# Attention scores on the full 128×128 tensor array: widened query and key views, zeroed lower key partitions, and tensor-engine warm-up before the scores

A Trainium2 kernel in raw Bass, reviewed for correctness before it was run.

## The reference

~~~python
import numpy as np
import jax
import jax.numpy as jnp
def _softmax(x, axis=-1):
    return jax.nn.softmax(x, axis=axis)
def _gelu(x):
    return jax.nn.gelu(x, approximate=True)
def _silu(x):
    return jax.nn.silu(x)
def _sigmoid(x):
    return jax.nn.sigmoid(x)
def _layernorm(x, axis=-1, eps=1e-05):
    m = jnp.mean(x, axis=axis, keepdims=True)
    v = jnp.var(x, axis=axis, keepdims=True)
    return (x - m) / jnp.sqrt(v + eps)
def _scatter_add(tgt, idx, src, axis=0):
    return tgt.at[idx].add(src)
def _segment_sum(src, seg, n):
    return jax.ops.segment_sum(src, seg, n)
kernel_name = 'mk_vit_tower_cls_d1_tok_img256_r4_f965d7'
def setup_inputs(seed: int=0):
    np.random.seed(seed)
    _w = jnp.asarray
    def _rec_inputs():
        import jax
        import jax.numpy as jnp
        _rk = jax.random.key(seed)
        x = -0.000596345 + 1.00056 * jax.random.normal(jax.random.fold_in(_rk, 1), (32, 64, 64, 3), jnp.float32)
        cls_tok = 0.02 * jax.random.normal(jax.random.fold_in(_rk, 5), (1, 1, 64), jnp.float32)
        return (x, cls_tok)
    x, cls_tok = _rec_inputs()
    def _L0_tok_setup():
        import jax, jax.numpy as jnp
        import numpy as np
        M1 = 20
        M2 = 20
        def _spectral_conv(x, w):
            B, Cin, H, W = x.shape
            x_ft = jnp.fft.rfft2(x, norm='ortho')
            out = jnp.einsum('bixy,ioxy->boxy', x_ft[:, :, :M1, :M2], w.astype(x_ft.dtype))
            out_ft = jnp.zeros((B, w.shape[1], H, W // 2 + 1), dtype=x_ft.dtype)
            out_ft = out_ft.at[:, :, :M1, :M2].set(out)
            return jnp.fft.irfft2(out_ft, s=(H, W), norm='ortho')
        def _gelu(x):
            return jax.nn.gelu(x, approximate=False)
        key = jax.random.key(seed)
        ks = jax.random.split(key, 16)
        B, H, W, width = (16, 64, 64, 32)
        scale = 1.0 / (width * width)
        d = {}
        d['coords'] = jax.random.normal(ks[0], (B, H, W, 3), dtype=jnp.float32)
        d['fc0_w'] = jax.random.normal(ks[1], (3, width), dtype=jnp.float32) * 0.1
        d['fc0_b'] = jnp.zeros((width,), dtype=jnp.float32)
        for i in range(4):
            d[f'sw{i}'] = scale * jax.random.normal(ks[2 + i], (width, width, M1, M2), dtype=jnp.float32)
            d[f'cw{i}'] = jax.random.normal(ks[6 + i], (width, width), dtype=jnp.float32) * 0.1
            d[f'cb{i}'] = jnp.zeros((width,), dtype=jnp.float32)
        d['fc1_w'] = jax.random.normal(ks[10], (width, 64), dtype=jnp.float32) * 0.1
        d['fc1_b'] = jnp.zeros((64,), dtype=jnp.float32)
        d['fc2_w'] = jax.random.normal(ks[11], (64, 1), dtype=jnp.float32) * 0.1
        d['fc2_b'] = jnp.zeros((1,), dtype=jnp.float32)
        return d
    _L0_tok_all = _L0_tok_setup()
    _L0_tok_in = {k: v for k, v in _L0_tok_all.items() if k in ('fc0_w', 'fc0_b', 'sw0', 'cw0', 'cb0', 'sw1', 'cw1', 'cb1', 'sw2', 'cw2', 'cb2', 'sw3', 'cw3', 'cb3', 'fc1_w', 'fc1_b', 'fc2_w', 'fc2_b')}
    del _L0_tok_all
    def _L0_attn_setup():
        import jax, jax.numpy as jnp
        import numpy as np
        import math
        RADIUS = 32
        NUM_HEADS = 8
        B, L, DIM = (2, 2048, 64)
        key = jax.random.key(seed)
        k1, k2, k3, k4, k5 = jax.random.split(key, 5)
        s_in = 1.0 / math.sqrt(DIM)
        return {'x': jax.random.normal(k1, (B, L, DIM), dtype=jnp.float32), 'w_qkv': jax.random.normal(k2, (DIM, 3 * DIM), dtype=jnp.float32) * s_in, 'b_qkv': jax.random.normal(k3, (3 * DIM,), dtype=jnp.float32) * 0.01, 'w_proj': jax.random.normal(k4, (DIM, DIM), dtype=jnp.float32) * s_in, 'b_proj': jax.random.normal(k5, (DIM,), dtype=jnp.float32) * 0.01}
    _L0_attn_all = _L0_attn_setup()
    _L0_attn_in = {k: v for k, v in _L0_attn_all.items() if k in ('w_qkv', 'b_qkv', 'w_proj', 'b_proj')}
    del _L0_attn_all
    def _L0_ffn_setup():
        import jax, jax.numpy as jnp
        import numpy as np
        TOP_K = 6
        LN_EPS = 1e-05
        key = jax.random.key(seed)
        ks = jax.random.split(key, 4)
        B, S, D, E = (2, 64, 64, 64)
        x = jax.random.normal(ks[0], (B, S, D), dtype=jnp.float32)
        gate_w = jax.random.normal(ks[1], (E, D), dtype=jnp.float32) * 0.02
        lattice_weights = jax.random.normal(ks[2], (E, D, D), dtype=jnp.float32) * 0.02
        out_w = jax.random.normal(ks[3], (D, D), dtype=jnp.float32) * 0.02
        out_b = jnp.zeros((D,), dtype=jnp.float32)
        ln_g = jnp.ones((D,), dtype=jnp.float32)
        ln_b = jnp.zeros((D,), dtype=jnp.float32)
        return {'x': x, 'gate_w': gate_w, 'lattice_weights': lattice_weights, 'out_w': out_w, 'out_b': out_b, 'ln_g': ln_g, 'ln_b': ln_b}
    _L0_ffn_all = _L0_ffn_setup()
    _L0_ffn_in = {k: v for k, v in _L0_ffn_all.items() if k in ('gate_w', 'lattice_weights', 'out_w', 'out_b', 'ln_g', 'ln_b')}
    del _L0_ffn_all
    return {'x': x, 'cls_tok': cls_tok, 'L0_tok_fc0_w': _L0_tok_in['fc0_w'], 'L0_tok_fc0_b': _L0_tok_in['fc0_b'], 'L0_tok_sw0': _L0_tok_in['sw0'], 'L0_tok_cw0': _L0_tok_in['cw0'], 'L0_tok_cb0': _L0_tok_in['cb0'], 'L0_tok_sw1': _L0_tok_in['sw1'], 'L0_tok_cw1': _L0_tok_in['cw1'], 'L0_tok_cb1': _L0_tok_in['cb1'], 'L0_tok_sw2': _L0_tok_in['sw2'], 'L0_tok_cw2': _L0_tok_in['cw2'], 'L0_tok_cb2': _L0_tok_in['cb2'], 'L0_tok_sw3': _L0_tok_in['sw3'], 'L0_tok_cw3': _L0_tok_in['cw3'], 'L0_tok_cb3': _L0_tok_in['cb3'], 'L0_tok_fc1_w': _L0_tok_in['fc1_w'], 'L0_tok_fc1_b': _L0_tok_in['fc1_b'], 'L0_tok_fc2_w': _L0_tok_in['fc2_w'], 'L0_tok_fc2_b': _L0_tok_in['fc2_b'], 'L0_attn_w_qkv': _L0_attn_in['w_qkv'], 'L0_attn_b_qkv': _L0_attn_in['b_qkv'], 'L0_attn_w_proj': _L0_attn_in['w_proj'], 'L0_attn_b_proj': _L0_attn_in['b_proj'], 'L0_ffn_gate_w': _L0_ffn_in['gate_w'], 'L0_ffn_lattice_weights': _L0_ffn_in['lattice_weights'], 'L0_ffn_out_w': _L0_ffn_in['out_w'], 'L0_ffn_out_b': _L0_ffn_in['out_b'], 'L0_ffn_ln_g': _L0_ffn_in['ln_g'], 'L0_ffn_ln_b': _L0_ffn_in['ln_b']}
def reference(x, cls_tok, L0_tok_fc0_w, L0_tok_fc0_b, L0_tok_sw0, L0_tok_cw0, L0_tok_cb0, L0_tok_sw1, L0_tok_cw1, L0_tok_cb1, L0_tok_sw2, L0_tok_cw2, L0_tok_cb2, L0_tok_sw3, L0_tok_cw3, L0_tok_cb3, L0_tok_fc1_w, L0_tok_fc1_b, L0_tok_fc2_w, L0_tok_fc2_b, L0_attn_w_qkv, L0_attn_b_qkv, L0_attn_w_proj, L0_attn_b_proj, L0_ffn_gate_w, L0_ffn_lattice_weights, L0_ffn_out_w, L0_ffn_out_b, L0_ffn_ln_g, L0_ffn_ln_b):
    import jax
    import jax.numpy as jnp
    def _L0_tok_ref(coords, fc0_w, fc0_b, sw0, cw0, cb0, sw1, cw1, cb1, sw2, cw2, cb2, sw3, cw3, cb3, fc1_w, fc1_b, fc2_w, fc2_b):
        import jax, jax.numpy as jnp
        import numpy as np
        M1 = 20
        M2 = 20
        def _spectral_conv(x, w):
            B, Cin, H, W = x.shape
            x_ft = jnp.fft.rfft2(x, norm='ortho')
            out = jnp.einsum('bixy,ioxy->boxy', x_ft[:, :, :M1, :M2], w.astype(x_ft.dtype))
            out_ft = jnp.zeros((B, w.shape[1], H, W // 2 + 1), dtype=x_ft.dtype)
            out_ft = out_ft.at[:, :, :M1, :M2].set(out)
            return jnp.fft.irfft2(out_ft, s=(H, W), norm='ortho')
        def _gelu(x):
            return jax.nn.gelu(x, approximate=False)
        x = coords @ fc0_w + fc0_b
        x = jnp.transpose(x, (0, 3, 1, 2))
        for sw, cw, cb in ((sw0, cw0, cb0), (sw1, cw1, cb1), (sw2, cw2, cb2), (sw3, cw3, cb3)):
            x1 = _spectral_conv(x, sw)
            x2 = jnp.einsum('bchw,oc->bohw', x, cw) + cb[None, :, None, None]
            x = _gelu(x1 + x2)
        x = jnp.transpose(x, (0, 2, 3, 1))
        x = _gelu(x @ fc1_w + fc1_b)
        return (x @ fc2_w + fc2_b)[..., 0]
    def _L0_attn_ref(x, w_qkv, b_qkv, w_proj, b_proj):
        import jax, jax.numpy as jnp
        import numpy as np
        import math
        RADIUS = 32
        NUM_HEADS = 8
        B, L, DIM = (2, 2048, 64)
        B, L, dim = x.shape
        H = NUM_HEADS
        hd = dim // H
        R = RADIUS
        W = 2 * R + 1
        scale = math.sqrt(hd)
        qkv = x @ w_qkv + b_qkv
        qkv = qkv.reshape(B, L, 3, H, hd)
        qkv = jnp.transpose(qkv, (2, 0, 3, 1, 4))
        q = qkv[0].reshape(B * H, L, hd)
        k = qkv[1].reshape(B * H, L, hd)
        v = qkv[2].reshape(B * H, L, hd)
        k_p = jnp.pad(k, ((0, 0), (R, R), (0, 0)))
        v_p = jnp.pad(v, ((0, 0), (R, R), (0, 0)))
        idx = jnp.arange(L)[:, None] + jnp.arange(W)[None, :]
        k_w = k_p[:, idx]
        v_w = v_p[:, idx]
        scores = jnp.einsum('bld,blwd->blw', q, k_w) / scale
        attn = jax.nn.softmax(scores, axis=-1)
        out = jnp.einsum('blw,blwd->bld', attn, v_w)
        out = out.reshape(B, H, L, hd)
        out = jnp.transpose(out, (0, 2, 1, 3)).reshape(B, L, dim)
        return out @ w_proj + b_proj
    def _L0_ffn_ref(x, gate_w, lattice_weights, out_w, out_b, ln_g, ln_b):
        import jax, jax.numpy as jnp
        import numpy as np
        TOP_K = 6
        LN_EPS = 1e-05
        logits = jnp.einsum('bsd,ed->bse', x, gate_w)
        top_logits, indices = jax.lax.top_k(logits, TOP_K)
        scores = jax.nn.softmax(top_logits, axis=-1)
        W_sel = lattice_weights[indices]
        xW = jnp.einsum('bsd,bskde->bske', x, W_sel)
        lattice_out = jnp.einsum('bske,bsk->bse', xW, scores)
        proj = jnp.einsum('bsd,ed->bse', lattice_out, out_w) + out_b
        h = x + proj
        mu = jnp.mean(h, axis=-1, keepdims=True)
        var = jnp.mean(jnp.square(h - mu), axis=-1, keepdims=True)
        return (h - mu) * jax.lax.rsqrt(var + LN_EPS) * ln_g + ln_b
    h = _L0_tok_ref(x, L0_tok_fc0_w, L0_tok_fc0_b, L0_tok_sw0, L0_tok_cw0, L0_tok_cb0, L0_tok_sw1, L0_tok_cw1, L0_tok_cb1, L0_tok_sw2, L0_tok_cw2, L0_tok_cb2, L0_tok_sw3, L0_tok_cw3, L0_tok_cb3, L0_tok_fc1_w, L0_tok_fc1_b, L0_tok_fc2_w, L0_tok_fc2_b)
    h = jnp.concatenate([jnp.broadcast_to(cls_tok, (h.shape[0], 1, h.shape[2])), h], axis=1)
    h = h + _L0_attn_ref(_layernorm(h, axis=-1), L0_attn_w_qkv, L0_attn_b_qkv, L0_attn_w_proj, L0_attn_b_proj)
    h = h + _L0_ffn_ref(_layernorm(h, axis=-1), L0_ffn_gate_w, L0_ffn_lattice_weights, L0_ffn_out_w, L0_ffn_out_b, L0_ffn_ln_g, L0_ffn_ln_b)
    return h
_drawn_inputs = setup_inputs
def setup_inputs(seed=0):
    import zlib
    import numpy as np
    out = dict(_drawn_inputs(seed))
    spreads = {'L0_tok_fc0_b': (0.0, 0.1),
     'L0_tok_cb0': (0.0, 0.1),
     'L0_tok_cb1': (0.0, 0.1),
     'L0_tok_cb2': (0.0, 0.1),
     'L0_tok_cb3': (0.0, 0.1),
     'L0_tok_fc1_b': (0.0, 0.1),
     'L0_ffn_out_b': (0.0, 0.1),
     'L0_ffn_ln_g': (1.0, 0.2),
     'L0_ffn_ln_b': (0.0, 0.1)}
    factors = {'L0_tok_sw0': 8.0,
     'L0_tok_sw1': 8.0,
     'L0_tok_sw2': 8.0,
     'L0_tok_sw3': 8.0,
     'L0_ffn_gate_w': 6.68,
     'L0_ffn_lattice_weights': 5.434,
     'L0_ffn_out_w': 5.365}
    for name, (base, spread) in spreads.items():
        noise = np.random.default_rng([zlib.crc32(name.encode()), seed]).standard_normal(out[name].shape)
        drawn = base * np.exp(spread * noise) if base else spread * noise
        out[name] = jnp.asarray(drawn.astype(out[name].dtype))
    for name, factor in factors.items():
        out[name] = (out[name] * factor).astype(out[name].dtype)
    return out
~~~

## The kernel before

This version passed the check below.

Parts that the change does not touch are left out, as marked.

~~~python
from contextlib import ExitStack
import concourse.bass as bass
from concourse import mybir
NIMG, GRID, CH, MODES, LAYERS = 32, 64, 32, 20, 4
FC = 64
RI = 2
B4 = 4
NG = 4
GIMG = B4 * NG
PASSES = NIMG // GIMG
PIX = GRID * GRID
BANK = 512
KYG = MODES // B4
KXD = MODES // B4
MIXB = KYG * KXD
KOUT = RI * MODES
Q = 32
OCT = 8
NOCT = GIMG // OCT
ROUNDS = GIMG // 2
SPW = KYG * KOUT
N_MIX = (MIXB + 3) // 4
SETS = 2
RING = 4
SLOT = [0, 1, 2, 3, 0]
PARTS = [(0, 3), (3, KYG)]
FB = 4
BIAS = CH
DH0 = CH + 1
EH0 = DH0 + KOUT
TABLE = EH0 + 4 * Q
TOK = GRID + 1
HEADS, HD = 8, 8
EXPERTS, TOPK = 64, 6
RADIUS = 32
EPS = 1e-5
NT = NIMG * TOK
BC = 4
NC = NIMG // BC
CT = BC * TOK
NZ = 5
ZT = NT // NZ
VH = HD + 1
LW = EXPERTS + 2
SENTINEL = -3.0e38
LB = 8
LK = NIMG // LB
PAIRS = EXPERTS // 2
PROJECT_AT = [(k + 2) * PAIRS + 8 + 2 * i for k in range(LK - 1) for i in range(LB // BC)]
ADD_AT = [n + 2 for n in PROJECT_AT]
CENTRE_AT = [(k + 2) * PAIRS + 14 for k in range(LK - 1)]
FINISH_AT = [(k + 2) * PAIRS + 20 for k in range(LK - 1)]
ZR = 6
LN_STEP = 13
SELECTED = EXPERTS // 8
LAG = 3
TAIL_LOADS = 13
CONST_LOADS = 8
F32, BF16 = mybir.dt.float32, mybir.dt.bfloat16
ALU = mybir.AluOpType
ACT = mybir.ActivationFunctionType
AX = mybir.AxisListType
# ... lines 63 to 84 left out
def vit_kernel(nc, coords_w, coords_c, expand0, fc0_t, tables, spec_w, fc1_w, fc1_b, fc2_w, fc2_b,
# ... lines 86 to 89 left out
    with ctx:
        def sb(name, shape, dt=F32):
            return ctx.enter_context(nc.sbuf_tensor(name, shape, dt))
        def sem(name):
            return ctx.enter_context(nc.semaphore(name))
        X = sb("X", [128, NG, B4, 4, 4, GRID])
        XC = sb("XC", [128, GIMG, 2, GRID])
        WORK = sb("WORK", [128, 2 * 5120])
        SPEC = sb("SPEC", [128, KYG, MODES, RI * GIMG])
        SW = sb("SW", [128, RING, B4, MODES * CH])
        MIXED = sb("MIXED", [128, MIXB * 128])
# ... lines 101 to 103 left out
        XP = work[:, 0:4096].rearrange("p (s h u c v) -> p s h u c v", s=4, h=2, c=CH, v=2)
        Z = work[:, 4096:8192].rearrange("p (s y c v) -> p s y c v", s=4, c=CH, v=2)
        G = work[:, 0:8192].rearrange("p (s b h o v) -> p s b h o v", s=2, b=B4, o=CH, v=2)
        MODE = spec_mem[:, 0:2 * MODES * 2 * CH].rearrange("p (s k y o) -> p s k y o", s=2, y=2, o=2 * CH)
        FH = work[:, 4096:8192].rearrange("p (r n) -> p r n", n=BANK)
        HO = work[:, 8192:10240].rearrange("p (a b) -> p a b", a=4)
        DW = sb("DW", [128, 2, 2 * Q])
        EW = sb("EW", [128, 3 * GRID])
        ident = sb("ident", [128, 128])
        TABLES = sb("TABLES", [128, LAYERS, TABLE])
        NOW = sb("NOW", [128, TABLE])
# ... lines 115 to 121 left out
        WQKV, WP = sb("WQKV", [GRID, 3 * GRID]), sb("WP", [GRID, GRID])
        BQK, BV, BP = sb("BQK", [GRID, 2]), sb("BV", [TOK, GRID]), sb("BP", [TOK, GRID])
        GATE, WO, OB = sb("GATE", [GRID, EXPERTS]), sb("WO", [128, GRID]), sb("OB", [TOK, GRID])
        LNG, LNB = sb("LNG", [TOK, GRID]), sb("LNB", [TOK, GRID])
        HM = sb("HM", [GRID, HEADS])
        OUTSIDE = sb("OUTSIDE", [TOK, TOK])
        BAND4 = sb("BAND4", [TOK, 4 * TOK])
        T1 = work[:, 0:5120].rearrange("p (s a b) -> p s a b", s=2, a=KOUT)
        TR = work[:, 5120:10240].rearrange("p (r a b c) -> p r a b c", r=2, a=B4, b=MODES)
        PSALL = ctx.enter_context(nc.psum_tensor("PSALL", [128, 8, BANK], F32))
        PS = [PSALL[:, i, :] for i in range(8)]
# ... lines 133 to 135 left out
        NF = GIMG * FB
# ... lines 137 to 142 left out
        stored = [Count(sem(f"spectrum_stored{i}"), 1, unit=16 * (b - a)) for i, (a, b) in enumerate(PARTS)]
        loaded_first = [Count(sem(f"first_modes_loaded{i}"), 1, unit=64) for i in range(len(PARTS))]
        loaded = [None] + [Count(sem(f"modes_loaded{g}"), 1, unit=64) for g in range(1, NG)]
        ih_full, g_ready = Count(sem("inverse_rows_full"), 2 * NG), Count(sem("inverse_rows_ready"), 4 * NG, credit=4)
        x_full, x_ready = Count(sem("x_full"), 4 * NG, credit=16), Count(sem("x_ready"), 4 * NG, credit=16)
        now_set = Count(sem("layer_tables_set"), 1)
        released = sem("tensor_released")
        c0_full, z0_ready = Count(sem("coords_columns_full"), 1), Count(sem("coords_rows_on_partitions"), NOCT)
        s0_full, s0_ready = Count(sem("coords_spectrum_full"), 1), Count(sem("coords_spectrum_ready"), 1)
        w0_full, w0_ready = Count(sem("fc0_pointwise_full"), 1), Count(sem("fc0_pointwise_ready"), 1)
        xw_in, xc_in = Count(sem("coords_pixels_loaded"), 1, unit=16), Count(sem("coords_loaded"), 1, unit=16)
        fc1_full, fc1_ready = Count(sem("fc1_full"), NF), Count(sem("fc1_ready"), NF)
        fc2_full, fc2_ready = Count(sem("fc2_full"), GIMG), Count(sem("fc2_ready"), GIMG)
        ho_out = Count(sem("hidden_stored"), NG, unit=128)
        COLUMN_COUNTS = [xp_ready, c_full, z_ready]
        LAYER_COUNTS = [sp_full, sp_ready, mix_full, mix_ready, piece_used, ih_full, g_ready, x_full, x_ready, now_set
                        ] + piece_in + stored + loaded_first + loaded[1:]
        PASS_COUNTS = [c0_full, z0_ready, s0_full, s0_ready, w0_full, w0_ready, xw_in, xc_in,
                       fc1_full, fc1_ready, fc2_full, fc2_ready, ho_out]
        arena = X[:].rearrange("p g b q c w -> p (g b q c w)")
        H = arena[0:TOK, 0:2048].rearrange("p (b d) -> p b d", b=NIMG)
        Y = arena[0:TOK, 2048:6144].rearrange("p (b t d) -> p b t d", b=NIMG, t=2)
        TMP = arena[0:TOK, 6144:8192].rearrange("p (b d) -> p b d", b=NIMG)
        YT = arena[:, 8192:8192 + NT]
        QT = arena[0:GRID, 10272:10272 + NT]
        KT = arena[0:GRID, 12352:12352 + NT]
        V = T1[0:TOK, 0].rearrange("p a b -> p (a b)")[:, 0:NIMG * HEADS * VH].rearrange("p (b h e) -> p b h e", b=NIMG, h=HEADS)
        O = T1[0:TOK, 1].rearrange("p a b -> p (a b)")[:, 0:2048].rearrange("p (b d) -> p b d", b=NIMG)
        modes_mem = TR.rearrange("p r a b c -> p (r a b c)")
        KM = modes_mem[0:GRID, 0:2 * HEADS * CT].rearrange("p (r h t) -> p r h t", r=2, h=HEADS)
        sw_mem = SW[:].rearrange("p a b c -> p (a b c)")
        HT = HEADS * TOK
        PR = sw_mem[0:TOK, 0:4 * HT].rearrange("p (r h t) -> p r h t", r=4, h=HEADS)
        PT = sw_mem[0:TOK, 4 * HT:6 * HT].rearrange("p (r h t) -> p r h t", r=2, h=HEADS)
        NV = TMP
        OT = MIXED[0:GRID, 0:2 * CT].rearrange("p (r t) -> p r t", r=2)
        LG = arena[0:TOK, 12352:12352 + NIMG * LW].rearrange("p (b e) -> p b e", b=NIMG)
        LR = MIXED[0:TOK, 0:NIMG * LW].rearrange("p (b e) -> p b e", b=NIMG)
        SC = arena[0:TOK, 10272:10272 + NIMG * EXPERTS].rearrange("p (b e) -> p b e", b=NIMG)
        SC2 = T1[0:TOK].rearrange("p s a b -> p (s a b)")[:, 0:2 * NIMG * EXPERTS].rearrange("p (b t e) -> p b t e", b=NIMG, t=2)
        ZX = modes_mem[:, NT:NT + ZR * ZT].rearrange("p (r t) -> p r t", r=ZR)
        LT = modes_mem[:, 0:NT]
        SHM = sw_mem[:, 0:NT // 2].bitcast(BF16)
        SLOZ = sw_mem[:, NT // 2:NT].bitcast(BF16)
        SLO = SLOZ[0:EXPERTS]
        REST = sw_mem[:, 6 * HT + 2048:6 * HT + 2048 + NT]
        WE = spec_mem[:, 0:EXPERTS // 2 * GRID].rearrange("p (e d) -> p e d", d=GRID)
        SEL = sw_mem[:, 6 * HT:6 * HT + 2048].bitcast(BF16).rearrange("p (e n) -> p e n", n=128)
        SQ = T1[0:TOK].rearrange("p s a b -> p (s a b)")[:, 0:NIMG * GRID].rearrange("p (b d) -> p b d", b=NIMG)
        M8 = spec_mem[0:TOK, 2560:2560 + NIMG * 8].rearrange("p (b e) -> p b e", b=NIMG)
        smx = sb("smx", [TOK, NIMG, HEADS])
        emx = sb("emx", [TOK, NIMG, HEADS])
        rden = sb("rden", [TOK, NIMG, HEADS])
        st = sb("st", [TOK, 4, NIMG])
        h_in, last_h_in, tail_w = sem("tokens_loaded"), sem("last_tokens_loaded"), sem("tail_weights_loaded")
        hidden_tokens = hid_scr.rearrange("p g b (h w) -> h (p g b) w", w=GRID)
        we_in, sel_ready, zeros_set = sem("expert_weights_loaded"), sem("selector_ready"), sem("low_zeros_set")
        nv_full, nv_ready, em_ready, nw_ready = sem("outside_full"), sem("outside_ready"), sem("exp_max_ready"), sem("outside_weighed")
        ones_set = sem("ones_set")
        high_ready, rest_ready, mid_ready, lo_ready = sem("high_ready"), sem("rest_ready"), sem("middle_ready"), sem("low_ready")
        dve_step = sem("dve_step")
        var_ready, dev_ready = sem("variance_ready"), sem("deviation_ready")
        centred, squared, y_ready = sem("centred"), sem("squared"), sem("layernorm_ready")
        hb_ready, hl_ready, ob_ready = sem("residual_and_bias_ready"), sem("residual_and_shift_ready"), sem("output_bias_ready")
        chosen, weighed, ln_ready, scaled = sem("chosen"), sem("chosen_weighed"), sem("last_layernorm_ready"), sem("last_scaled")
        yt_full, yt_ready = sem("yt_full"), sem("yt_ready")
        q_full, q_ready = sem("q_full"), sem("q_ready")
        k_full, k_ready = sem("k_full"), sem("k_ready")
        v_full, v_ready = sem("v_full"), sem("v_ready")
        km_ready, s_full, s_ready = sem("masked_keys_ready"), sem("scores_full"), sem("scores_ready")
        max_ready, sub_ready, exp_ready = sem("max_ready"), sem("shifted_ready"), sem("exp_ready")
        pt_full, pt_ready = sem("pt_full"), sem("pt_ready")
        o_full, o_ready = sem("o_full"), sem("o_ready")
        ot_full, ot_ready = sem("ot_full"), sem("ot_ready")
        pj_full, pj_ready = sem("projected_full"), sem("projected_ready")
        lg_full, lg_ready = sem("logits_full"), sem("logits_ready")
        le_ready, lx_ready, sc_ready = sem("shifted_logits_ready"), sem("exp_logits_ready"), sem("expert_scores_ready")
        st_full, lo_copied = sem("st_full"), sem("low_rest_copied")
        bc_full, zx_ready, zx_used = sem("broadcast_full"), sem("zx_ready"), sem("zx_used")
        lt_full, lt_ready = sem("lt_full"), sem("lt_ready")
        f_full, f_ready = sem("ffn_full"), sem("ffn_ready")
        out_ready, last_ready, out_stored = sem("out_ready"), sem("last_chunk_ready"), sem("out_stored")
        SPR = [PSALL[:, 2 * i:2 * i + 2, 0:4 * TOK] for i in range(2)]
        PTP = PSALL[:, 4:6, 0:4 * TOK]
# ... lines 227 to 237 left out
        def tail_tensor(pe):
            pe.wait_ge(tail_w, 16 * TAIL_LOADS)
            def transposes(c, src, width, dst, full):
                for i in range(BC):
                    m = pe.transpose(dst[0:width, i * TOK:(i + 1) * TOK], src(c * BC + i), ident[0:TOK, 0:TOK])
                m.then_inc(full, 1)
            def qkv(c):
                pe.wait_ge(yt_ready, c + 1)
                x = YT[0:GRID, c * CT:(c + 1) * CT]
                if c:
                    pe.wait_ge(q_ready, c)
                pe.matmul(PS[2][0:GRID, 0:CT], WQKV[:, 0:GRID], x, start=True, stop=True).then_inc(q_full, 1)
                if c:
                    pe.wait_ge(k_ready, c)
                pe.matmul(PS[3][0:GRID, 0:CT], WQKV[:, GRID:2 * GRID], x, start=True, stop=True).then_inc(k_full, 1)
                if c:
                    pe.wait_ge(v_ready, c)
                for i in range(BC):
                    b = c * BC + i
                    m = pe.matmul(PS[4][0:TOK, i * GRID:(i + 1) * GRID], YT[0:GRID, b * TOK:(b + 1) * TOK],
                                  WQKV[:, 2 * GRID:3 * GRID], start=True, stop=True)
                m.then_inc(v_full, 1)
            def outside_sums(c):
                pe.wait_ge(v_ready, c + 1)
                if c >= 2:
                    pe.wait_ge(nv_ready, c - 1)
                pe.matmul(PS[5 + c % 2][0:TOK, 0:BC * GRID].rearrange("p (b h e) -> p b h e", b=BC, h=HEADS), OUTSIDE[:],
                          V[:, c * BC:(c + 1) * BC, :, 0:HD], start=True, stop=True).then_inc(nv_full, 1)
            for c in range(NC + 2):
                if c < NC:
                    pe.wait_ge(y_ready, c * BC // LB + 1)
                    if c >= 2:
                        pe.wait_ge(yt_ready, c - 1)
                    transposes(c, lambda b: Y[:, b, 0, :], GRID, PS[c % 2], yt_full)
                if 1 <= c <= NC:
                    qkv(c - 1)
                if c >= 2:
                    outside_sums(c - 2)
            def scores(b):
                if b == 0:
                    pe.wait_ge(q_ready, NC)
                    pe.wait_ge(k_ready, NC)
                    pe.wait_ge(v_ready, NC)
                    pe.wait_ge(yt_ready, NC)
                    pe.wait_ge(nv_ready, NC)
                    pe.wait_ge(ones_set, 1)
                if b % BC == 0:
                    pe.wait_ge(km_ready, HEADS * (b // BC + 1))
                if b >= 2:
                    pe.wait_ge(s_ready, b - 1)
                for hf in range(2):
                    m = pe.matmul(SPR[b % 2][0:TOK, hf, :], QT[:, b * TOK:(b + 1) * TOK],
                                  KM[:, b // BC % 2, 4 * hf:4 * hf + 4, b % BC * TOK:(b % BC + 1) * TOK],
                                  start=True, stop=True)
                m.then_inc(s_full, 1)
            def turn_probs(b):
                pe.wait_ge(exp_ready, b + 1)
                if b:
                    pe.wait_ge(pt_ready, b)
                for h in range(HEADS):
                    m = pe.transpose(PTP[0:TOK, h // 4, h % 4 * TOK:(h % 4 + 1) * TOK], PR[:, b % 4, h, :],
                                     ident[0:TOK, 0:TOK])
                m.then_inc(pt_full, 1)
            def values(b):
                pe.wait_ge(pt_ready, b + 1)
                if b % BC == 0 and b:
                    pe.wait_ge(o_ready, b // BC)
                for h in range(HEADS):
                    m = pe.matmul(PS[6][0:TOK, (b % BC * HEADS + h) * VH:(b % BC * HEADS + h + 1) * VH], PT[:, b % 2, h, :],
                                  V[:, b, h, :], start=True, stop=True)
                m.then_inc(o_full, 1)
            def turn_attended(c):
                pe.wait_ge(o_ready, c + 1)
                if c:
                    pe.wait_ge(pj_ready, c)
                transposes(c, lambda b: O[:, b, :], GRID, PS[7], ot_full)
            def project(c):
                pe.wait_ge(ot_ready, c + 1)
                for i in range(BC):
                    m = pe.matmul(PS[7][0:TOK, i * GRID:(i + 1) * GRID], OT[:, c % 2, i * TOK:(i + 1) * TOK], WP[:],
                                  start=True, stop=True)
                m.then_inc(pj_full, 1)
            for i in range(NIMG + LAG + 3):
# ... lines 321 to 330 left out
            for c in range(NC + 1):
# ... lines 332 to 336 left out
                if c:
# ... lines 338 to 340 left out
                    for i in range(BC):
                        b = (c - 1) * BC + i
                        m = pe.matmul(PS[2 + (c - 1) % 2][0:TOK, i * EXPERTS:(i + 1) * EXPERTS],
                                      YT[0:GRID, b * TOK:(b + 1) * TOK], GATE[:], start=True, stop=True)
                    m.then_inc(lg_full, 1)
            for c in range(NC):
# ... lines 347 to 355 left out
            def broadcast(n):
                z, ep = n // PAIRS, n % PAIRS
                if ep == 0:
                    chunks = -(-(z + 1) * ZT // CT)
                    pe.wait_ge(mid_ready, chunks)
                    pe.wait_ge(lo_ready, chunks)
                if n >= 4:
                    pe.wait_ge(zx_ready, n - 3)
                pe.matmul(PS[n % 4][:, 0:ZT], SEL[:, ep, :], SHM[:, z * ZT:(z + 1) * ZT], start=True, stop=False)
                pe.matmul(PS[n % 4][:, 0:ZT], SEL[:, ep, :], SLOZ[:, z * ZT:(z + 1) * ZT],
                          start=False, stop=True).then_inc(bc_full, 1)
            def expert_products(n):
                z, ep = n // PAIRS, n % PAIRS
# ... lines 369 to 371 left out
                for i in range(2):
                    m = pe.matmul(PS[4 + z % 2][64 * i:64 * i + GRID, 0:ZT], WE[:, ep + i, :], ZX[:, (n + i) % ZR, :],
                                  start=(ep == 0), stop=(ep == PAIRS - 2), tile_position=(0, 64 * i), skip_group_check=True)
                m.then_inc(zx_used, 1)
            def output_projection(c):
                pe.wait_ge(lt_ready, -(-(c + 1) * CT // ZT))
                if c == 0:
                    pe.wait_ge(rest_ready, NC)
                if c >= 2:
                    pe.wait_ge(f_ready, c - 1)
                for i in range(BC):
                    b = c * BC + i
                    m = pe.matmul(PS[6 + c % 2][0:TOK, i * GRID:(i + 1) * GRID], LT[:, b * TOK:(b + 1) * TOK], WO[:],
                                  start=True, stop=True)
                m.then_inc(f_full, 1)
            for n in range(0, NZ * PAIRS + 4, 2):
# ... lines 388 to 396 left out
        def tail_scalar(act):
# ... lines 398 to 401 left out
            def feature_rows(c, rows, done):
                act.wait_ge(yt_full, done + c + 1)
                nc.scalar.copy(YT[0:rows, c * CT:(c + 1) * CT], PS[c % 2][0:rows, 0:CT]).then_inc(yt_ready, 1)
            def deviation(n, k):
                a = slice(k * LB, (k + 1) * LB)
# ... lines 407 to 413 left out
            for c in range(NC):
                if c + 1 < NC:
                    feature_rows(c + 1, GRID, 0)
                act.wait_ge(q_full, c + 1)
                nc.scalar.activation(QT[:, c * CT:(c + 1) * CT], PS[2][0:GRID, 0:CT], ACT.Identity, bias=BQK[:, 0:1]
                                     ).then_inc(q_ready, 1)
                act.wait_ge(k_full, c + 1)
                nc.scalar.activation(KT[:, c * CT:(c + 1) * CT], PS[3][0:GRID, 0:CT], ACT.Identity, bias=BQK[:, 1:2]
                                     ).then_inc(k_ready, 1)
                if c:
# ... lines 424 to 426 left out
            def mask_keys(c, heads):
                for h in heads:
                    nc.scalar.activation(KM[:, c % 2, h, :], KT[:, c * CT:(c + 1) * CT], ACT.Copy,
                                         scale=HM[:, h:h + 1]).then_inc(km_ready, 1)
            mask_keys(0, range(HEADS))
            for i in range(LN_STEP + (LK - 1) * LB + 3):
                if i < NIMG - BC:
# ... lines 434 to 469 left out
            def high_part(c):
                act.wait_ge(st_full, c + 1)
                nc.scalar.copy(SHM[:, c * CT:(c + 1) * CT], PS[6 + c % 2][:, 0:CT]).then_inc(high_ready, 1)
            high_part(0)
            high_part(1)
            exp_logits(LK - 1)
            for c in range(NC):
                if c + 2 < NC:
                    high_part(c + 2)
                act.wait_ge(rest_ready, c + 1)
                nc.scalar.copy(SLO[:, c * CT:(c + 1) * CT], REST[0:EXPERTS, c * CT:(c + 1) * CT]).then_inc(lo_copied, 1)
            for z in range(NZ):
                if z >= 2:
# ... lines 483 to 490 left out
        def turn_out(act, c):
            act.wait_ge(ot_full, c + 1)
            nc.scalar.copy(OT[:, c % 2, :], PS[7][0:GRID, 0:CT]).then_inc(ot_ready, 1)
        def tail_pool(pool):
            pool.wait_ge(tail_w, 16 * TAIL_LOADS)
# ... lines 496 to 502 left out
            def weigh_outside(c):
                a = slice(c * BC, (c + 1) * BC)
                pool.wait_ge(em_ready, c + 1)
                nc.gpsimd.tensor_tensor(NV[:, a].rearrange("p b (h e) -> p (b h) e", h=HEADS),
                                        NV[:, a].rearrange("p b (h e) -> p (b h) e", h=HEADS),
                                        emx[:, a].rearrange("p b h -> p (b h)").unsqueeze(2).broadcast_to([TOK, BC * HEADS, HD]),
                                        ALU.mult).then_inc(nw_ready, 1)
            pool.wait_ge(nv_ready, NC)
            for i in range(LN_STEP + (LK - 1) * LB + 2):
                if i < NIMG:
                    pool.wait_ge(max_ready, i + 1)
                    nc.gpsimd.tensor_tensor(PR[:, i % 4], PR[:, i % 4],
                                            smx[:, i, :].unsqueeze(2).broadcast_to([TOK, HEADS, TOK]),
                                            ALU.subtract).then_inc(sub_ready, 1)
                if i < 2 * SELECTED:
                    r, e = 64 * (i // SELECTED), i % SELECTED * 8
                    pool.wait_ge(sub_ready, i + 1)
                    nc.gpsimd.tensor_copy(SEL[r:r + EXPERTS].rearrange("p a n -> p (a n)").rearrange("p (e n) -> p e n", e=EXPERTS)[:, e:e + 8],
                                          ident[r:r + EXPERTS, r + e:r + e + 8].unsqueeze(2).broadcast_to([EXPERTS, 8, GRID])
                                          ).then_inc(sel_ready, 1)
                    pool.wait_ge(sel_ready, i + 1)
# ... lines 524 to 535 left out
            for c in range(NC):
                t = slice(c * CT, (c + 1) * CT)
                pool.wait_ge(lo_copied, c + 1)
                nc.gpsimd.tensor_tensor(SLO[:, t], REST[0:EXPERTS, t], SLO[:, t], ALU.subtract).then_inc(lo_ready, 1)
# ... lines 540 to 552 left out
        def tail_vector(dve):
# ... lines 554 to 562 left out
            def centre(src, k):
                a = slice(k * LB, (k + 1) * LB)
                link(nc.vector.reduce_sum(st[:, 0, a], src[:, a], AX.X))
                link(nc.vector.tensor_scalar(st[:, 0, a], st[:, 0, a], 1.0 / GRID, None, ALU.mult))
                nc.vector.tensor_tensor(TMP[:, a], src[:, a], over(st[:, 0, a]), ALU.subtract).then_inc(centred, 1)
            def deviations(squares, n, k):
                a = slice(k * LB, (k + 1) * LB)
                dve.wait_ge(squared, n * LK + k + 1)
                link(nc.vector.reduce_sum(st[:, 1, a], squares[:, a], AX.X))
                nc.vector.tensor_scalar(st[:, 1, a], st[:, 1, a], 1.0 / GRID, EPS, ALU.mult, ALU.add).then_inc(var_ready, 1)
                dve.wait_ge(dev_ready, n * LK + k + 1)
                link(nc.vector.reciprocal(st[:, 3, a], st[:, 2, a]))
                return a
            dve.wait_ge(tail_w, 16 * TAIL_LOADS)
            dve.wait_ge(h_in, 32)
            for k in range(LK + 1):
                if k == LK - 1:
                    dve.wait_ge(last_h_in, 16)
                if k < LK:
                    centre(H, k)
                if k:
                    a = deviations(Y[:, :, 1, :], 0, k - 1)
                    nc.vector.tensor_tensor(Y[:, a, 0, :], TMP[:, a], over(st[:, 3, a]), ALU.mult).then_inc(y_ready, 1)
            nc.vector.memset(V[:, :, :, HD:VH], 1.0).then_inc(ones_set, 1)
            for c in range(NC):
                heads = lambda x: x.rearrange("p b (h e) -> p b h e", h=HEADS)
                dve.wait_ge(v_full, c + 1)
                nc.vector.tensor_tensor(V[:, c * BC:(c + 1) * BC, :, 0:HD],
                                        heads(PS[4][0:TOK, 0:BC * GRID].rearrange("p (b d) -> p b d", b=BC)),
                                        heads(rows(BV[:], BC)), ALU.add).then_inc(v_ready, 1)
            def attended(c):
                a = slice(c * BC, (c + 1) * BC)
                heads = lambda x: x.rearrange("p b (h e) -> p (b h) e", h=HEADS)
                sums = PS[6][0:TOK, 0:BC * HEADS * VH].rearrange("p (n e) -> p n e", e=VH)
                inverse = rden[:, a, :].rearrange("p b h -> p (b h)")
                dve.wait_ge(o_full, (c + 1) * BC)
                nc.vector.reciprocal(inverse.unsqueeze(2), sums[:, :, HD:VH])
                dve.wait_ge(nw_ready, c + 1)
                link(nc.vector.tensor_tensor(heads(O[:, a, :]), sums[:, :, 0:HD], heads(NV[:, a, :]), ALU.subtract))
                nc.vector.tensor_tensor(heads(O[:, a, :]), heads(O[:, a, :]),
                                        inverse.unsqueeze(2).broadcast_to([TOK, BC * HEADS, HD]), ALU.mult).then_inc(o_ready, 1)
            def residual(c):
                a = slice(c * BC, (c + 1) * BC)
                dve.wait_ge(pj_full, c + 1)
                if c == 0:
                    dve.wait_ge(hb_ready, 1)
                nc.vector.tensor_tensor(H[:, a, :], PS[7][0:TOK, 0:BC * GRID].rearrange("p (b d) -> p b d", b=BC),
                                        H[:, a, :], ALU.add).then_inc(pj_ready, 1)
            for i in range(LN_STEP + (LK - 1) * LB + 3):
                if i < NIMG:
# ... lines 613 to 615 left out
                    nc.vector.tensor_tensor(
                        PR[:, i % 4].rearrange("p (a h) t -> p a (h t)", a=2), SPR[i % 2][0:TOK],
                        BAND4[:].unsqueeze(1).broadcast_to([TOK, 2, 4 * TOK]), ALU.mult).then_inc(s_ready, 1)
                    dve.wait_ge(s_ready, i + 1)
# ... lines 620 to 658 left out
            def high_and_middle(k):
                for c in range(k * LB // BC, (k + 1) * LB // BC):
                    t = slice(c * CT, (c + 1) * CT)
                    dve.wait_ge(high_ready, c + 1)
                    nc.vector.tensor_tensor(REST[:, t], PS[6 + c % 2][:, 0:CT], SHM[:, t], ALU.subtract).then_inc(rest_ready, 1)
                    dve.wait_ge(rest_ready, c + 1)
                    nc.vector.tensor_copy(SHM[64:128, t], REST[64:128, t]).then_inc(mid_ready, 1)
# ... lines 666 to 672 left out
            F = SC
# ... lines 674 to 709 left out
        def _(sp):
            for dst, src in [(DW, dft_w), (TABLES, tables)]:
                sp.dma_start(dst[:], src).then_inc(first_consts, 16)
            for dst, src in [(E0, expand0), (F0, fc0_t), (EW, idft_w), (ident, ident_in),
                             (W1, fc1_w), (B1, fc1_b), (W2, fc2_w), (B2, fc2_b)]:
                sp.dma_start(dst[:], src).then_inc(consts, 16)
# ... lines 716 to 757 left out
            with sp.Fori(0, PASSES) as p:
                layer(p, 0, True)
                turn.next()
                with sp.Fori(1, LAYERS) as l:
# ... lines 762 to 774 left out
        def _(pe):
# ... lines 776 to 781 left out
            def dft_columns(s):
                for i in range(2):
                    for h in range(2):
                        for j in range(2):
                            for p in range(4):
                                m = pe.matmul(w_bank[p][64 * j:64 * j + 64, 256 * i:256 * i + 256], DW[Q * p:Q * p + Q, h, :],
                                              XP[Q * p:Q * p + Q, s + i, h, 4 * j:4 * j + 4].rearrange("p u c v -> p c u v"),
                                              start=(h == 0), stop=(h == 1), skip_group_check=True, tile_position=(Q * p, 64 * j))
                return m
            def columns(r):
# ... lines 792 to 797 left out
            def dft_rows(bank, at, s):
                for kyg in range(KYG):
                    m = pe.matmul(bank[:, at + kyg * KOUT:at + kyg * KOUT + 128],
                                  Z[:, s, 2 * kyg:2 * kyg + 2].rearrange("p y c v -> p (y c v)"), NOW[:, DH0:DH0 + 128],
                                  start=True, stop=True)
                return m
            def rows(k):
# ... lines 805 to 823 left out
            def forward_first():
# ... lines 825 to 830 left out
                for i in range(OCT):
                    for p in range(4):
                        m = pe.matmul(mix_bank[0][Q * p:Q * p + Q, i * CH:(i + 1) * CH], F0[:, i, :], NOW[0:CH, 0:CH],
                                      start=True, stop=True, tile_position=(0, Q * p))
                m.then_inc(w0_full.sem, 1)
                for s in range(NOCT):
# ... lines 837 to 840 left out
                for r in range(ROUNDS):
                    if r >= 2:
                        turn.wait(sp_ready, r - 1)
                    for i in range(2 * r, 2 * r + 2):
                        m = pe.matmul(spec_bank[r % 2][:, i % 2 * SPW:(i % 2 + 1) * SPW], E0[:, i % OCT, :],
                                      S0[:, i // OCT * SPW:(i // OCT + 1) * SPW], start=True, stop=True)
                    m.then_inc(sp_full.sem, 1)
                passes.wait(w0_ready, 1)
            def mix():
                for blk in range(MIXB):
# ... lines 851 to 857 left out
                    for q in range(B4):
                        c = (4 * kxd + q) * CH
                        m = pe.matmul(mix_bank[job % 2][32 * q:32 * q + RI * GIMG, (blk % 4) * 128:(blk % 4 + 1) * 128],
                                      SPEC[:, kyg, 4 * kxd + q, :], pieces[SLOT[kyg]][:, :, c:c + CH],
                                      start=True, stop=True, tile_position=(0, 32 * q))
                    if kxd == KXD - 1:
                        m.then_inc(piece_used.sem, 1)
                    if blk % 4 == 3 or blk == MIXB - 1:
                        if kxd == KXD - 1:
                            m = pe.matmul(mix_bank[job % 2][32 * q:32 * q + RI * GIMG, (blk % 4) * 128:(blk % 4 + 1) * 128],
                                          SPEC[:, kyg, 4 * kxd + q, :], pieces[SLOT[kyg]][:, :, c:c + CH],
                                          start=True, stop=True, tile_position=(0, 32 * q))
                        m.then_inc(mix_full.sem, 1)
            def inverse_rows(n, y):
# ... lines 872 to 880 left out
                for a, b in ((0, 8), (8, MODES // 2)):
                    for z in range(2):
                        for x in range(2):
                            m = pe.matmul(PSALL[64 * z:64 * z + 64, 4 + 2 * x + a // 8, 0:(b - a) * 2 * CH],
                                          NOW[64 * x:64 * x + 64, EH0 + 64 * z:EH0 + 64 * z + 64],
                                          MODE[64 * x:64 * x + 64, n % 2, a:b, y, :],
                                          start=True, stop=True, tile_position=(64 * x, 64 * z))
                m.then_inc(ih_full.sem, 1)
            def pointwise(n, t, first):
# ... lines 890 to 894 left out
                for p in range(4):
                    row = slice(Q * p, Q * p + Q)
                    for q in range(4):
                        col = slice(Q * q, Q * q + Q)
                        if first:
                            pe.matmul(PS[p % 2 * 2 + p // 2][col, :], W0[row, SETS * q + t, :],
                                      XC[row, n * B4:(n + 1) * B4].rearrange("p b c w -> p (b c w)"),
                                      start=True, stop=True, skip_group_check=True, tile_position=(Q * p, Q * q))
                        else:
                            pe.matmul(PS[p % 2 * 2 + p // 2][col, :], NOW[row, 0:CH],
                                      X[row, n, :, q, 2 * t:2 * t + 2, :].rearrange("p b c w -> p b (c w)"),
                                      start=True, stop=True, skip_group_check=True, tile_position=(Q * p, Q * q))
            def inverse_columns(n, t, y):
                for p in range(2):
                    for x in range(2):
# ... lines 910 to 912 left out
                        for c in range(2):
                            h = 4 * (2 * p + t)
                            for z in range(2):
                                m = pe.matmul(PS[2 * p + z][:, 2 * b * GRID:(2 * b + 2) * GRID],
                                              G[64 * z:64 * z + 64, n % 2, b, h:h + 4, :, c].rearrange("p q o -> p (q o)"),
                                              EW[64 * z:64 * z + 64, (1 - c) * GRID:(3 - c) * GRID],
                                              start=False, stop=True, skip_group_check=True, tile_position=(64 * z, 0))
                    if y:
                        m.then_inc(x_full.sem, 1)
# ... lines 922 to 1109 left out
def constants():
# ... lines 1111 to 1139 left out
    return {
        "dft_w": dft_w.reshape(128, 2, 2 * Q).astype(f), "rows": rows,
        "head_mask": np.kron(np.eye(HEADS, dtype=f), np.ones((HD, 1), f)),
        "outside": 1 - band, "band4": np.tile(band * f(HD ** -0.5), (1, 4)),
        "idft_w": np.pad(idft_w.reshape(128, GRID), ((0, 0), (GRID, GRID))).astype(f), "ident": np.eye(128, dtype=f),
    }
def layout(inputs):
# ... lines 1147 to 1168 left out
    for l in range(LAYERS):
        table[:, l, 0:CH], table[:, l, BIAS] = np.tile(tok[f"cw{l}"].T, (4, 1)), np.tile(tok[f"cb{l}"], 4)
# ... lines 1171 to 1175 left out
    d["fc1_w"] = np.tile(tok["fc1_w"], (B4, 1))
    d["fc1_b"] = np.tile(tok["fc1_b"], 2)[:, None]
# ... lines 1178 to 1185 left out
    every = lambda v: np.tile(v, (TOK, 1))
    d["b_v"], d["b_proj"] = every(att["b_qkv"][2 * GRID:]), every(att["b_proj"])
    d["gate_w"], d["out_w"] = ffn["gate_w"].T, np.tile(ffn["out_w"].T, (2, 1))
    d["w_expert"] = ffn["lattice_weights"].reshape(EXPERTS // 2, 128, GRID).transpose(1, 0, 2)
    d["out_b"], d["ln_g"], d["ln_b"] = every(ffn["out_b"]), every(ffn["ln_g"]), every(ffn["ln_b"])
    d["cls_rows"] = np.tile(a["cls_tok"].reshape(1, 1, GRID), (1, NIMG, 1))
    return {k: np.ascontiguousarray(v) for k, v in d.items()}
INS = ["coords_w", "coords_c", "expand0", "fc0_t", "tables", "spec_w", "fc1_w", "fc1_b", "fc2_w", "fc2_b",
       "w_qkv", "b_qk", "b_v", "w_proj", "b_proj", "gate_w", "w_expert", "out_w", "out_b", "ln_g", "ln_b", "cls_rows",
       "head_mask", "outside", "band4", "dft_w", "idft_w", "ident"]
def program(nc, arrays):
    args = [nc.dram_tensor(f"in_{n}", arrays[n].shape, F32, kind="ExternalInput").ap() for n in INS]
    args.append(nc.dram_tensor("spec_scr", (MODES, RI, GIMG, MODES * CH), F32).ap())
    args.append(nc.dram_tensor("hid_scr", (PASSES, NG, B4, PIX), F32).ap())
    args.append(nc.dram_tensor("out", (NIMG, TOK, GRID), F32, kind="ExternalOutput").ap())
# ... lines 1201 to 1210 left out
~~~

## The change

The score matmuls used 64 contraction rows and 65 stationary columns, so half of the array's rows and nearly half of its columns stood idle. This version reads queries through `QTW` and masked keys through `KMZ`, both 128 partitions high, and zeroes the lower key half so that whatever lies under the queries contributes nothing. Score rows past the 65 tokens are never read. Ten discarded identity matmuls ahead of the first score keep the tensor engine busy so that its clock is up when the scores begin.

~~~diff
--- before.py
+++ after.py
@@ -163,14 +163,16 @@
         H = arena[0:TOK, 0:2048].rearrange("p (b d) -> p b d", b=NIMG)
         Y = arena[0:TOK, 2048:6144].rearrange("p (b t d) -> p b t d", b=NIMG, t=2)
         TMP = arena[0:TOK, 6144:8192].rearrange("p (b d) -> p b d", b=NIMG)
         YT = arena[:, 8192:8192 + NT]
-        QT = arena[0:GRID, 10272:10272 + NT]
+        QTW = arena[:, 10272:10272 + NT + 128]
+        QT = QTW[0:GRID, 0:NT]
         KT = arena[0:GRID, 12352:12352 + NT]
         V = T1[0:TOK, 0].rearrange("p a b -> p (a b)")[:, 0:NIMG * HEADS * VH].rearrange("p (b h e) -> p b h e", b=NIMG, h=HEADS)
         O = T1[0:TOK, 1].rearrange("p a b -> p (a b)")[:, 0:2048].rearrange("p (b d) -> p b d", b=NIMG)
         modes_mem = TR.rearrange("p r a b c -> p (r a b c)")
-        KM = modes_mem[0:GRID, 0:2 * HEADS * CT].rearrange("p (r h t) -> p r h t", r=2, h=HEADS)
+        KMZ = modes_mem[:, 0:2 * HEADS * CT].rearrange("p (r h t) -> p r h t", r=2, h=HEADS)
+        KM = KMZ[0:GRID]
         sw_mem = SW[:].rearrange("p a b c -> p (a b c)")
         HT = HEADS * TOK
         PR = sw_mem[0:TOK, 0:4 * HT].rearrange("p (r h t) -> p r h t", r=4, h=HEADS)
         PT = sw_mem[0:TOK, 4 * HT:6 * HT].rearrange("p (r h t) -> p r h t", r=2, h=HEADS)
@@ -195,8 +197,9 @@
         rden = sb("rden", [TOK, NIMG, HEADS])
         st = sb("st", [TOK, 4, NIMG])
         h_in, last_h_in, tail_w = sem("tokens_loaded"), sem("last_tokens_loaded"), sem("tail_weights_loaded")
         hidden_tokens = hid_scr.rearrange("p g b (h w) -> h (p g b) w", w=GRID)
+        keys_zeroed = sem("lower_keys_zeroed")
         we_in, sel_ready, zeros_set = sem("expert_weights_loaded"), sem("selector_ready"), sem("low_zeros_set")
         nv_full, nv_ready, em_ready, nw_ready = sem("outside_full"), sem("outside_ready"), sem("exp_max_ready"), sem("outside_weighed")
         ones_set = sem("ones_set")
         high_ready, rest_ready, mid_ready, lo_ready = sem("high_ready"), sem("rest_ready"), sem("middle_ready"), sem("low_ready")
@@ -280,15 +283,18 @@
                     pe.wait_ge(v_ready, NC)
                     pe.wait_ge(yt_ready, NC)
                     pe.wait_ge(nv_ready, NC)
                     pe.wait_ge(ones_set, 1)
+                    pe.wait_ge(keys_zeroed, 1)
+                    for i in range(10):
+                        pe.matmul(SPR[0][:, 0, :], ident[:], KMZ[:, 0, 0:4, 0:TOK], start=True, stop=True)
                 if b % BC == 0:
                     pe.wait_ge(km_ready, HEADS * (b // BC + 1))
                 if b >= 2:
                     pe.wait_ge(s_ready, b - 1)
                 for hf in range(2):
-                    m = pe.matmul(SPR[b % 2][0:TOK, hf, :], QT[:, b * TOK:(b + 1) * TOK],
-                                  KM[:, b // BC % 2, 4 * hf:4 * hf + 4, b % BC * TOK:(b % BC + 1) * TOK],
+                    m = pe.matmul(SPR[b % 2][:, hf, :], QTW[:, b * TOK:b * TOK + 128],
+                                  KMZ[:, b // BC % 2, 4 * hf:4 * hf + 4, b % BC * TOK:(b % BC + 1) * TOK],
                                   start=True, stop=True)
                 m.then_inc(s_full, 1)
             def turn_probs(b):
                 pe.wait_ge(exp_ready, b + 1)
@@ -583,8 +589,9 @@
                 if k:
                     a = deviations(Y[:, :, 1, :], 0, k - 1)
                     nc.vector.tensor_tensor(Y[:, a, 0, :], TMP[:, a], over(st[:, 3, a]), ALU.mult).then_inc(y_ready, 1)
             nc.vector.memset(V[:, :, :, HD:VH], 1.0).then_inc(ones_set, 1)
+            nc.vector.memset(KMZ[GRID:128], 0.0).then_inc(keys_zeroed, 1)
             for c in range(NC):
                 heads = lambda x: x.rearrange("p b (h e) -> p b h e", h=HEADS)
                 dve.wait_ge(v_full, c + 1)
                 nc.vector.tensor_tensor(V[:, c * BC:(c + 1) * BC, :, 0:HD],
~~~

## The check

The check is the build for the chip, then a run in the instruction-level simulator with its race detector on. The run must end, and the outputs must be finite and agree with the reference within bounds. The ways it can end:

A. it passes
B. a data race: two accesses to the same memory (SBUF, PSUM or DRAM) that nothing orders, a PSUM bank conflict among them
C. a semaphore race: a wait that different increments can meet, or an increment or clear that is not ordered with a wait and can change what the wait sees
D. deadlock or hang: instructions wait on each other for ever, whether the build finds the cycle, the simulator stops, or the run times out
E. NaN or inf turns up in an output or on the way
F. wrong values: finite, but they differ from the reference by more than the check allows
G. a read of memory that was never written or still holds another tile's data, or an access out of bounds
H. the build refuses the kernel: no space, an operand or instruction that the hardware rules do not allow, or a check of the builder such as low-precision accumulation
I. the chip stops the program with an error

## The review, before the run

**Extent of the wide views.** `QTW` spans arena columns 10272 to 12480, and the arena has 16384. The largest slice, at b = 31, is 2015:2143, or absolute 12287:12415. Its last 63 columns lie in `KT`. `pe.wait_ge(q_ready, NC)` and `pe.wait_ge(k_ready, NC)` cover every write there on partitions 0–63. `KMZ` is 2·8·260 = 4160 of the 5120 columns of `modes_mem`. Both fit.

**Lower partitions of the queries.** Partitions 64–127 of `QTW` still hold `X` from the last layer. They were written, and should be finite activations. `YT` ends at 10272, so it does not touch them. `SC` and `LG` also use partition 64 of these columns, but they appear to belong to the phase after `lg_full`, which follows every score on PE.

**Lower partitions of the keys.** The DVE memset of `KMZ[GRID:128]` overlaps `FH` and `HO` in `WORK`. DVE has passed `dve.wait_ge(last_h_in, 16)` by then. The last tokens come through `hid_scr`, so the `HO` stores and the fc2 reads of `FH` should lie behind that wait. PE takes `pe.wait_ge(keys_zeroed, 1)` before any wide read. There is one increment and one wait, and the memset depends on nothing in the scores, so no cycle forms. `LT` and `ZX` reuse the columns only in the expert phase.

**PSUM.** The score output is 260 fp32 columns, inside one 512-column bank. Banks 0 to 6 were drained according to the waits on `yt_ready`, `q_ready`, `k_ready`, `v_ready` and `nv_ready`. The reader still takes `SPR[i % 2][0:TOK]`, and `s_ready` still guards reuse. The warm-ups and score 0 write bank 0 from the same engine, each with `start=True`.

**Values.** The lower products are finite times zero, and rows 65–127 of the scores are dropped. Rows 0–64 keep their result.

**Warm-up operands: least trust.** The moving operand is `KMZ[:, 0, 0:4, 0:TOK]`, which covers all 128 partitions. The memset covers only 64–127. Partitions 0–63 are `KM[:, 0, 0:4, 0:TOK]`, which ACT writes in `mask_keys(0, range(HEADS))`: each call fills `KM[:, c % 2, h, :]` and increments `km_ready`.

The PE order is the waits on `q_ready`, `k_ready`, `v_ready`, `yt_ready`, `nv_ready`, `ones_set` and `keys_zeroed`, then ten matmuls, and only then `pe.wait_ge(km_ready, HEADS * (b // BC + 1))`. So the read comes before the only semaphore that publishes those bytes.

None of the earlier waits stands in for it:
- `q_ready` and `k_ready` come from the ACT loop ahead of `mask_keys(0)`, and `yt_ready` from `feature_rows` calls made by that loop's last trip.
- `v_ready`, `ones_set` and `keys_zeroed` come from DVE, which does not wait on the masks.
- `nv_ready` must be an ACT evacuation: Pool cannot read PSUM, and the shown DVE loop does not do it. It most likely ends before `mask_keys(0)`. Its code is among the lines left out, so this is the one link not read directly.

By the ScalarE timing in the Trainium skill (ScalarE: Activation LUTs), eight 260-column activations with a pointer scale take about 3 to 4 µs. The ten warm-ups start in that window, once `nv_ready` reaches 8. PE therefore reads heads 0–3, columns 0–64, while ACT writes them.

Discarding the result protects the numbers but not the ordering. The bytes are old but written, so this is neither NaN nor an uninitialised read. The race detector should report ACT's write of `KM` against PE's read. Moving the `km_ready` wait above the loop, or feeding the warm-up from `ident` alone, would remove it.

Later reuse is safe: the masks for chunk 2 overwrite slot 0 after scores that follow the warm-ups on PE.

Chances: A 8%, B 85%, C 1%, D 1%, E 1%, F 1%, G 2%, H 1%, I 0%.

Forecast: B

## The result

The version failed with a data race.

~~~text
RaceCondition: Single-core race (core 0)
READ(WORK) without proper synchronization with prior op WRITE(WORK) which is Activation instruction #417, but this READ is only synchronized with Activation instructions through #416.
Prior Instruction I-5278 : ACT Activation wait:S[k_ready]>=8 out=[dt.float32@WORK_set+5120:[[10240, 64], [1, 260]]] in=[dt.float32@X_set+12352:[[16384, 64], [1, 260]], 0, dt.float32@HM_set:[[8, 64], [1, 1]], 0] func=ActivationFunctionType.Copy  update:S[masked_keys_ready]++1
Current Instruction I-2994 :  PE Matmult wait:S[lower_keys_zeroed]>=1 out=[dt.float32@PSALL_set:[[4096, 128], [1, 260]]] in=[dt.float32@WORK_set+5120:[[10240, 128], [260, 4], [1, 65]], dt.float32@ident_set:[[128, 128], [1, 128]]] start_tensor_calc=True stop_tensor_calc=True tile_size=(128, 128) tile_position=(0, 0) 
~~~

## The repair

A later version passed the same check. Against the failing version:

~~~diff
--- before.py
+++ after.py
@@ -278,23 +278,24 @@
                     outside_sums(c - 2)
             def scores(b):
                 if b == 0:
                     pe.wait_ge(q_ready, NC)
                     pe.wait_ge(k_ready, NC)
                     pe.wait_ge(v_ready, NC)
                     pe.wait_ge(yt_ready, NC)
                     pe.wait_ge(nv_ready, NC)
                     pe.wait_ge(ones_set, 1)
+                if b % BC == 0:
+                    pe.wait_ge(km_ready, HEADS * (b // BC + 1))
+                if b == 0:
                     pe.wait_ge(keys_zeroed, 1)
                     for i in range(10):
                         pe.matmul(SPR[0][:, 0, :], ident[:], KMZ[:, 0, 0:4, 0:TOK], start=True, stop=True)
-                if b % BC == 0:
-                    pe.wait_ge(km_ready, HEADS * (b // BC + 1))
                 if b >= 2:
                     pe.wait_ge(s_ready, b - 1)
                 for hf in range(2):
                     m = pe.matmul(SPR[b % 2][:, hf, :], QTW[:, b * TOK:b * TOK + 128],
                                   KMZ[:, b // BC % 2, 4 * hf:4 * hf + 4, b % BC * TOK:(b % BC + 1) * TOK],
                                   start=True, stop=True)
                 m.then_inc(s_full, 1)
             def turn_probs(b):
                 pe.wait_ge(exp_ready, b + 1)
~~~

## Which parts matter

Each of these was run through the same check:

- only the part of the repair at lines 287 to 287 (from `pe.wait_ge(keys_zeroed, 1)`) of the failing version: passed the check
- only the part of the repair at lines 290 to 291 (from `if b % BC == 0:`) of the failing version: failed with a data race, as before

## Why

The fault lies in the order of the first call of `scores`. At b = 0 PE waits on `q_ready`, `k_ready`, `v_ready`, `yt_ready`, `nv_ready`, `ones_set` and `keys_zeroed`. It then issues `pe.matmul(SPR[0][:, 0, :], ident[:], KMZ[:, 0, 0:4, 0:TOK], start=True, stop=True)` ten times. Only after that does it reach `pe.wait_ge(km_ready, HEADS * (b // BC + 1))`.

`KMZ` spans all 128 partitions, but two engines fill it. DVE zeroes partitions 64–127 and increments `keys_zeroed`. ACT writes partitions 0–63, which are `KM`, in `mask_keys(0, range(HEADS))` and increments `km_ready` once per head. The warm-up reads both halves, and the waits ahead of it publish only the lower-key half.

The message shows this directly. Both accesses start at `WORK_set+5120`, the base of `modes_mem`.
- The write is `[[10240, 64], [1, 260]]`: 64 partitions by CT = 4·65 = 260 columns. Its source `X_set+12352` is the first column of `KT`, so c = 0. `HM_set` at offset 0 with the output at the base of `modes_mem` gives h = 0. This is the first activation of `mask_keys(0, range(HEADS))`.
- The read is `[[10240, 128], [260, 4], [1, 65]]`: 128 partitions, four heads, 65 columns each, with `ident` as the other operand. It carries `wait:S[lower_keys_zeroed]>=1`, which the code places directly before the first warm-up.
- The two overlap on partitions 0–63 and columns 5120 to 5184.

The checker adds that the read is ordered only after Activation instructions through #416, while the write is #417. Thus the seven waits together bring PE up to the ACT instruction just before the masks, and no further. The version before the change had no such fault, because its first read of `KM` came after the `km_ready` wait.

The repair has two parts. The first, at line 287, inserts the `km_ready` wait ahead of the warm-up loop and reopens `if b == 0:`. At b = 0 that wait asks for HEADS·1 = 8, which is all eight masks of chunk 0, and the warm-up reads heads 0–3 of that chunk. Run alone, this part passed, so it is the cure.

The second part, at lines 290 to 291, deletes the wait from its old place. Run alone it failed with a data race as before, as it leaves the warm-ups unguarded. With the first part in place the old wait is redundant, and removing it is tidying.

This is a real cure and not a silencing. PE now waits for the increments attached to the very writes it reads.

Some things are not settled. The message of the partial run that failed is not printed. No run measures whether the warm-up still pays now that it starts only after the masks. A wait for 4 would cover heads 0–3 by count, but it was not run.

## On a chip

On the code's evidence the outputs would not change: the warm-up results land in `SPR[0]`, and score 0 overwrites them from the same engine with `start=True` before `s_full` is raised; the reader's wait on it should be among the lines left out. The unordered read is still a real hazard in kind, as the Trainium skill (Trainium Architecture — The Big Picture) says of unsynchronised access to the same memory. No run on a chip is shown.

## The review in hindsight

The review was right, in place and in letter. The deciding step was splitting the 128-partition operand by writer, "The memset covers only 64–127", and then listing the PE waits in order: "So the read comes before the only semaphore that publishes those bytes." The tool names the same pair, an ACT mask write of chunk 0 and a warm-up matmul.

The one link it could not read, where `nv_ready` is incremented, was marked as open. The message does not show that line, but it settles what the forecast needed: PE's knowledge of ACT, with `nv_ready` included, ends at #416, one short of the first mask.

Of its two proposed repairs, moving the wait above the loop is what passed. Feeding the warm-up from `ident` alone was not run. Its findings on the extents, the stale lower query rows and the PSUM banks agree with the repaired version passing the same check.

## What to carry to other kernels

When a view is widened to more partitions, list every writer of the wider range and check, for each one, which wait orders its writes before the first read. A wait for the newly written half does not by itself cover the old half. Matmuls whose result is thrown away still read their operands, and the race detector holds them to the same ordering as any other. When instructions are inserted ahead of an existing wait, check whether they read what that wait guards.
